# A change to a kernel

A Trainium2 kernel in raw Bass. Each change is traced through the code before it is run; then its result is given, and at the end why.

## The kernel

This version passes the check below. Parts that the changes do not touch are left out, as marked.

~~~python
from contextlib import ExitStack
import numpy as np
import concourse.bass as bass
from concourse import mybir
ALU = mybir.AluOpType
ACT = mybir.ActivationFunctionType
AX = mybir.AxisListType
F32 = mybir.dt.float32
F32R = mybir.dt.float32r
I32 = mybir.dt.int32
BF16 = mybir.dt.bfloat16
P = 128
B, S, D = 4, 512, 256
KD = D // P
TB = S // P
NT = B * TB
UP = 32
RSQRT_MAGIC = 0x5F3759DF
def as32(ap):
    return ap.bitcast(F32)
class Chain:
    def __init__(self, eng, sem):
        self.eng, self.sem, self.n, self.base = eng, sem, 0, 0
    def start(self, base):
        self.n, self.base = 0, base
    def step(self, ins):
        self.n += 1
        ins.then_inc(self.sem, 1)
        self.eng.wait_ge(self.sem, UP + self.base + self.n)
# ... lines 30 to 33 left out
    for _ in range(steps):
# ... lines 35 to 47 left out
class Scope:
    def __init__(self, nc, ctx, tag, sems):
        self.nc, self.ctx, self.tag, self.sems = nc, ctx, tag, sems
    def sb(self, name, shape, dt=F32):
        return self.ctx.enter_context(self.nc.sbuf_tensor(f"{self.tag}_{name}", shape, dt))
    def ps(self, name, shape, dt=F32):
        return self.ctx.enter_context(self.nc.psum_tensor(f"{self.tag}_{name}", shape, dt))
    def sem(self, name):
        return self.sems.of[f"{self.tag}_{name}"]
    def dma_sem(self, name):
        return self.ctx.enter_context(self.nc.semaphore(f"{self.tag}_{name}"))
# ... lines 59 to 65 left out
        last = nc.vector.bn_stats(st[:, i, :], x)
    ch.step(last)
    nc.vector.memset(tmp[:, 0:1], 0.0)
    for i, _ in enumerate(tiles):
        last = nc.vector.bn_aggr(mv[:, i, :], st[:, i, :])
# ... lines 71 to 93 left out
AG = 2 * AH
SA_SEMS = ("split_done", "dve_steps", "xn_ready", "xs_ready", "tp_full", "tp_free_act", "tp_free_dve", "qkv_full",
           "qkv_free", "stacked", "s_full", "max_ready", "exp_ready", "norm_ready", "av_done", "o_free", "y_full",
           "y_added", "v_ready", "later_split", "w_high")
def self_attention(nc, sems, X, ident, later, ctx_dram, w_kv, w_q, x_dram, ln_g, ln_b, q_g, k_g, wqT, wkT, wvT, woT, b_o):
    with ExitStack() as ctx:
        sc = Scope(nc, ctx, "sa", sems)
        w_hi = sc.sb("w_hi", [P, KD, 3 * D], F32R)
        w_lo = sc.sb("w_lo", [P, KD, 3 * D], F32R)
        wo = sc.sb("wo", [P, KD, D])
        g_in = sc.sb("g_in", [P, KD])
# ... lines 105 to 109 left out
        rstd = sc.sb("rstd", [P, NT])
        tmp = sc.sb("tmp", [P, TB * AG])
        xn = sc.sb("xn", [P, TB, D])
        xT = sc.sb("xT", [P, KD, S])
# ... lines 114 to 127 left out
        w_st = prob[:, 0:3, :].rearrange("p a n -> p (a n)").rearrange("p (k n) -> p k n", k=KD)
# ... lines 129 to 135 left out
        loaded, x0_loaded, x_loaded, later_loaded = sc.dma_sem("loaded"), sc.dma_sem("x0_loaded"), sc.dma_sem("x_loaded"), sc.dma_sem("later_loaded")
        later_split = sc.sem("later_split")
        w_high, split_done = sc.sem("w_high"), sc.sem("split_done")
        dve_steps = sc.sem("dve_steps")
        xn_ready, xs_ready = sc.sem("xn_ready"), sc.sem("xs_ready")
        tp_full, tp_free_act, tp_free_dve = sc.sem("tp_full"), sc.sem("tp_free_act"), sc.sem("tp_free_dve")
# ... lines 142 to 145 left out
        y_full, y_added, v_ready = sc.sem("y_full"), sc.sem("y_added"), sc.sem("v_ready")
        N_ST = 3 * AH
        UN = AH * TB
# ... lines 149 to 153 left out
        first = Fills([f for u in sorted(next_fills) for f in next_fills[u]])
        steady = Fills([f for u in range(UN + 3) for f in turns.get(u, []) + next_fills.get(u, [])])
        final = Fills([f for u in range(UN + 3) for f in turns.get(u, [])])
# ... lines 157 to 159 left out
        START = (first, 0, 0, 0)
        block = ctx.enter_context(nc.Block())
        @block.sync
        def _(sp):
# ... lines 164 to 176 left out
            for n in range(3):
                if n > 0:
                    sp.wait_ge(later_split, UP + 2 * n)
                if n < KD:
                    for j in range(2):
                        rows = w_kv[n * P:(n + 1) * P, j * XH * XD:(j + 1) * XH * XD]
# ... lines 183 to 202 left out
        def _(pe):
            def fill(c, f):
# ... lines 205 to 231 left out
            def qkv(i, b):
# ... lines 233 to 235 left out
                for out, c0, n in ((p_qk, 0, 2 * D), (p_v, 2 * D, D)):
                    steps = [(x, w, k) for x, w in ((xh, w_hi), (xh, w_lo), (xl, w_hi)) for k in range(KD)]
# ... lines 238 to 512 left out
XH, XD = 16, 64
# ... lines 514 to 518 left out
XA_SEMS = ("dve_steps", "normed", "ln_normed", "xs_ready", "ls_ready", "bg_full", "bg_act", "rot_ready",
# ... lines 520 to 524 left out
        sc = Scope(nc, ctx, "xw", sems)
# ... lines 526 to 530 left out
def cross_attention(nc, sems, X, ident, weights, ctx_dram, cos, sin, lat_g, lat_b, ctx_g, ctx_b, w_o, b_o):
    with ExitStack() as ctx:
        sc = Scope(nc, ctx, "xa", sems)
        wq, wkv_hi, wkv_lo, cx = weights.wq, weights.wkv_hi, weights.wkv_lo, weights.cx
        wo = sc.sb("wo", [P, XP, D])
        g_in = sc.sb("g_in", [P, 2, KD])
# ... lines 537 to 540 left out
        ones = sc.sb("ones", [P, XD])
        NL = max(CT + TB, NT)
        st = sc.sb("st", [P, NL, 6])
        mv = sc.sb("mv", [P, NL, 2])
        rstd = sc.sb("rstd", [P, NL])
        tmp = sc.sb("tmp", [P, NL])
# ... lines 547 to 559 left out
        spread = sc.sb("spread", [P, 2 * S // P])
# ... lines 561 to 605 left out
        def slot(b, k):
# ... lines 607 to 663 left out
        def _(pe):
            pe.wait_ge(m["pool_steps"], UP + 1)
            def product(out, x, w, halves):
                steps = [(x[i], w[j], k) for i, j in halves for k in range(KD)]
# ... lines 668 to 709 left out
            def scores(b, u):
# ... lines 711 to 714 left out
                for j in range(2):
                    rows = slice(j * XD, (j + 1) * XD)
# ... lines 717 to 853 left out
        def _(dve):
# ... lines 855 to 908 left out
                nc.vector.tensor_tensor(cT_lo[:, :, :], cT[:, :, :], as32(cT_hi[:, :, :]), ALU.subtract).then_inc(m["xs_ready"], 1)
# ... lines 910 to 916 left out
                nc.vector.tensor_tensor(x, p_sum[:, :].rearrange("p (a d) -> p a d", d=D), x, ALU.add).then_inc(m["y_added"], 1)
# ... lines 918 to 926 left out
            def chunk(b, u):
# ... lines 928 to 933 left out
                if c >= 1:
                    if c == 1:
                        dve.wait_ge(m["sum_full"], UP + g - 1)
                        first = ex[:, (u - 1) % 4, :, :]
                    else:
                        dve.wait_ge(m["added"], UP + g * (PC - 1) + c - 1)
                        first = acc[:, p % 2, :, :]
# ... lines 941 to 996 left out
            ch.step(nc.vector.reciprocal(rcp[:, :], p_sum[:, :]))
            divide(b, k)
            for h in range(TB // 2):
                dve.wait_ge(m["y_full"], UP + 2 * b + h + 1)
                t = b * TB + 2 * h
                x = X[:, t:t + 2, :]
                nc.vector.tensor_tensor(x, p_s[:, h, :, 0:D], x, ALU.add).then_inc(m["y_added"], 1)
# ... lines 1004 to 1007 left out
LAT = 128
LP = LH // 2
LG = LH // 4
MASKED = -1e30
KEPT = TB * (TB + 1) // 2 * P
FIRST = [i * (i + 1) // 2 * P for i in range(TB)]
# ... lines 1014 to 1024 stand in the diff
        w_lo = sc.sb("w_lo", [P, KD, D + LAT], F32R)
        u_hi = sc.sb("u_hi", [P, 2 * D], F32R)
        u_lo = sc.sb("u_lo", [P, 2 * D], F32R)
        wo = sc.sb("wo", [P, KD, D])
        g_in = sc.sb("g_in", [P, KD])
        st = sc.sb("st", [P, NT, 6])
        mv = sc.sb("mv", [P, NT, 2])
        rstd = sc.sb("rstd", [P, NT])
        tmp = sc.sb("tmp", [P, NT])
        xn = sc.sb("xn", [P, TB, D])
        xT = sc.sb("xT", [P, KD, S])
        xh = sc.sb("xh", [P, KD, S], F32R)
        xl = sc.sb("xl", [P, KD, S], F32R)
        cT = xT[:, 0, :]
        ch_ = sc.sb("ch", [P, S], F32R)
# ... lines 1040 to 1042 left out
        v_next = xn
# ... lines 1044 to 1049 left out
        nmx = sc.sb("nmx", [P, LH, TB])
        rc = sc.sb("rc", [P, TB, 4])
        prob = sc.sb("prob", [P, NB_P, KEPT])
        pT0 = sc.sb("pT0", [P, 4, 3, S])
        w_st = flat(pT0[:, 0, :, :])[:, 0:KD * (D + LAT)].rearrange("p (k n) -> p k n", k=KD)
        u_st = pT0[:, 1, 0, :]
        pT = [big[:, 0:4 * 3 * S].rearrange("p (h t n) -> p h t n", h=4, t=3), pT0[:, :, :, :]]
# ... lines 1057 to 1062 stand in the diff
        p_s = sc.ps("p_s", [P, NB_S, S])
        p_o = sc.ps("p_o", [P, S])
        m = {n: sc.sem(n) for n in LA_SEMS} | {n: sc.dma_sem(n) for n in LA_DMA_SEMS}
        BANKS = [[(3, 0)], [(2, P), (0, 0)], [(1, 0)]]
        PROJ = [("C", 0), ("Q", 0), ("Q", 1)] + [("KV", i) for i in range(TB)]
        NPJ = len(PROJ)
# ... lines 1069 to 1077 left out
        BANK = {more: {f: i % NB_S for i, f in enumerate(USERS[more])} for more in (False, True)}
        BANK["first"] = {f: i % NB_S for i, f in enumerate(PROJ)}
        assert len(USERS[True]) % NB_S == 0
        turned_rows = [("T", kk) for kk in range(KD)]
        turned_stacks = [("ST", a) for a in range(2 * LP)]
        NORM_AT = {LAG + 9: 0, LAG + 13: 1}
        def fills(more):
            items = []
            for s in range(LH + LAG):
# ... lines 1087 to 1090 left out
                if s in NORM_AT:
                    items += [("N", NORM_AT[s])]
            items += (turned_stacks[0:LP] if more else []) + [("N", 2), ("N", 3)] + (turned_stacks[LP:] if more else [])
            return Fills(items + [("O", 0), ("O", 1)], ("N",))
        first, steady, final = Fills(turned_rows + turned_stacks), fills(True), fills(False)
        def counts(b, more):
            p = steady if more else final
            return p, first.count + b * steady.count, first.act[-1] + b * steady.act[-1], first.dve[-1] + b * steady.dve[-1]
        START = (first, 0, 0, 0)
# ... lines 1100 to 1104 left out
        def _(sp):
            sp.dma_start(w_st[:, :, 0:D], w_q.rearrange("(k p) n -> p k n", p=P)).then_inc(m["loaded"], 16)
            sp.dma_start(w_st[:, :, D:D + LAT], w_dkv.rearrange("(k p) n -> p k n", p=P)).then_inc(m["loaded"], 16)
            sp.dma_start(u_st[:, 0:D], w_uk).then_inc(m["loaded"], 16)
            sp.dma_start(u_st[:, D:2 * D], w_uv).then_inc(m["loaded"], 16)
            with nc.allow_non_contiguous_dma("small vector"):
                sp.dma_start(g_in[:, :], g_dram.rearrange("(k p) -> p k", p=P)).then_inc(m["loaded"], 16)
# ... lines 1112 to 1119 stand in the diff
            nc.gpsimd.memset(v[:, :, :, LD + 1:32], 0.0).then_inc(m["pool_steps"], 1)
            nc.gpsimd.memset(as32(qT[:, :, :]), 0.0).then_inc(m["pool_steps"], 1)
            nc.gpsimd.memset(mask_b[:, :], 0.0).then_inc(m["pool_steps"], 1)
            nc.gpsimd.memset(ident_b[:, :], 0.0).then_inc(m["pool_steps"], 1)
            pool.wait_ge(m["pool_steps"], UP + 5)
            nc.gpsimd.affine_select(out=mask_b[:, :], in_=mask_b[:, :], compare_op=ALU.is_ge, fill=MASKED, base=0,
                                    pattern=[[-1, P]], channel_multiplier=1).then_inc(m["pool_steps"], 1)
            nc.gpsimd.affine_select(out=ident_b[:, :], in_=ident_b[:, :], compare_op=ALU.not_equal, fill=1.0, base=0,
                                    pattern=[[-1, P]], channel_multiplier=1).then_inc(m["pool_steps"], 1)
        @block.tensor
        def _(pe):
            def fill(c, f):
                plan, _, act0, dve0 = c
                n = plan.no[f]
                pe.wait_ge(m["tp_free_act"], UP + act0 + plan.act[max(n - 1, 0)])
                pe.wait_ge(m["tp_free_dve"], UP + dve0 + plan.dve[max(n - 1, 0)])
                return p_tp[:, n % 2, :]
            def emptied(c, f):
                plan, _, act0, dve0 = c
                n = plan.no[f]
                pe.wait_ge(m["tp_free_act"], UP + act0 + plan.act[n + 1])
                pe.wait_ge(m["tp_free_dve"], UP + dve0 + plan.dve[n + 1])
            def turn_rows(c, f, b):
                if f[1] == 0:
                    pe.wait_ge(m["xn_ready"], UP + b + 1)
                bank = fill(c, f)
                for i in range(TB):
                    last = nc.tensor.transpose(bank[:, i * P:(i + 1) * P], xn[:, i, f[1] * P:(f[1] + 1) * P], ident[:, :])
                last.then_inc(m["tp_full"], 1)
            def turn_stack(c, f, b):
# ... lines 1150 to 1155 left out
                last.then_inc(m["tp_full"], 1)
            def project(f, b, bank):
                out = p_s[:, bank, :]
                steps = [(x, w, kk) for x, w in ((xh, w_hi), (xh, w_lo), (xl, w_hi)) for kk in range(KD)]
                if f[0] == "C":
                    pe.wait_ge(m["xs_ready"], UP + b + 1)
# ... lines 1162 to 1176 left out
            def turn_sums(c, g, b):
# ... lines 1178 to 1181 left out
                last.then_inc(m["tp_full"], 1)
            def turn_normed(c, k, b):
                emptied(c, ("N", LG - 1))
                bank = fill(c, ("O", k))
                rows = on[:, :, :, :, :].rearrange("p i g a d -> p i (g a d)")
# ... lines 1187 to 1189 left out
            def attention(b, more):
                c = counts(b, more)
                users = USERS[more]
                def take(f):
                    n = users.index(f)
                    if n >= NB_S:
                        before = users[n - NB_S]
# ... lines 1197 to 1285 left out
        def _(act):
# ... lines 1287 to 1297 left out
            def rows_out(c, b):
                plan, fills0, _, _ = c
                act.wait_ge(m["tp_full"], UP + fills0 + plan.no[("T", 0)] + 1)
                nc.scalar.activation(xT[:, 0, :], p_tp[:, 0, :], ACT.Identity, scale=g_in[:, 0:1]).then_inc(m["tp_free_act"], 1)
# ... lines 1302 to 1376 left out
        def _(dve):
# ... lines 1378 to 1384 left out
            def rows(b):
# ... lines 1386 to 1389 left out
            def rows_out(c):
                plan, fills0, _, _ = c
                dve.wait_ge(m["tp_full"], UP + fills0 + plan.no[("T", 1)] + 1)
                nc.vector.tensor_scalar(xT[:, 1, :], p_tp[:, 1, :], g_in[:, 1:2], None, ALU.mult).then_inc(m["tp_free_dve"], 1)
# ... lines 1394 to 1399 left out
                nc.vector.tensor_tensor(xl[:, :, :], xT[:, :, :], as32(xh[:, :, :]), ALU.subtract).then_inc(m["xs_ready"], 1)
# ... lines 1401 to 1426 left out
            def attention(b, more):
# ... lines 1428 to 1441 left out
                        nc.vector.tensor_copy(pT[h // 4 % 2][:, h % 4, n, c0:S], p_tp[:, plan.bank(("P", h, n)), c0:S]).then_inc(m["tp_free_dve"], 1)
# ... lines 1443 to 1452 left out
                                last = nc.vector.tensor_reduce(nmx[:, s, i:i + 1], p_s[:, BANK[more][("S", s, n)], c0:c0 + nk], AX.X, ALU.max,
                                                               negate=True)
# ... lines 1455 to 1479 left out
                dve.wait_ge(m["y_full"], UP + b + 1)
                dve.wait_ge(m["x2_stored"], 16)
                for i in range(TB):
                    x = flat(tile_of(X, b * TB + i))
                    last = nc.vector.tensor_tensor(x, p_s[:, i // 2, (i % 2) * D:(i % 2 + 1) * D], x, ALU.add)
                last.then_inc(m["y_added"], 1)
                dve.wait_ge(m["y_added"], UP + b + 1)
            ch.start(0)
            rms(0, TB)
            before = ch.n
            rows(0)
            dve.wait_ge(m["loaded"], W_LOADS)
            rows_out(START)
            split_rows(START)
            dve.wait_ge(m["w_high"], UP + 1)
            nc.vector.tensor_tensor(w_lo[:, :, :], w_st, as32(w_hi[:, :, :]), ALU.subtract).then_inc(m["w_split"], 1)
# ... lines 1496 to 1499 left out
            dve.wait_ge(m["pool_steps"], UP + 7)
            stack(0, slice(0, 2))
            for f in turned_stacks:
                stack_out(START, f)
            first_steps, loop_steps = ch.n, ch.n - before - start_extra + LG
            with dve.Fori(0, B - 1) as b:
                ch.start(first_steps + b * loop_steps)
                attention(b, True)
                assert ch.n == loop_steps, (ch.n, loop_steps)
            ch.start(first_steps + (B - 1) * loop_steps)
            attention(B - 1, False)
# ... lines 1511 to 1558 stand in the diff
            with nc.allow_non_contiguous_dma("small vectors"):
# ... lines 1560 to 1601 stand in the diff
            for nb in range(NB):
# ... lines 1603 to 1669 stand in the diff
            xs = [X[:, t, :] for t in range(NT)]
            row_stats(nc, ch, xs, st, mv, tmp)
# ... lines 1672 to 1690 stand in the diff
            for t in range(NT):
                last = nc.vector.max_index(ix[:, t, :], mx[:, t, :], lg[:, t, :])
# ... lines 1693 to 1754 stand in the diff
            last.then_inc(m["final"], 1)
def program(nc, x, w, out, until=9):
    with ExitStack() as ctx:
        X = ctx.enter_context(nc.sbuf_tensor("X", [P, NT, D], F32))
        ident = ctx.enter_context(nc.sbuf_tensor("ident", [P, P], F32))
        id_ready = ctx.enter_context(nc.semaphore("id_ready"))
        stored = ctx.enter_context(nc.semaphore("stored"))
        sems = Semaphores(nc, ctx, [f"{tag}_{n}" for tag, names in (("sa", SA_SEMS), ("xa", XA_SEMS), ("la", LA_SEMS), ("me", ME_SEMS))
                                    for n in names])
        with nc.Block() as block:
            @block.sync
            def _(sp):
                sems.raise_all(sp)
            @block.gpsimd
            def _(pool):
                nc.gpsimd.memset(ident[:, :], 0.0).then_inc(id_ready, 1)
                pool.wait_ge(id_ready, 1)
                nc.gpsimd.affine_select(out=ident[:, :], in_=ident[:, :], compare_op=ALU.not_equal, fill=1.0, base=0,
                                        pattern=[[-1, P]], channel_multiplier=1).then_inc(id_ready, 1)
        shared = ctx.enter_context(ExitStack())
        weights = CrossWeights(nc, shared, sems)
        self_attention(nc, sems, X, ident, weights, w["ctx_1024"], w["L0_xattn_Wkv"], w["L0_xattn_Wq"], x, w["L0_attn_ln_gamma"], w["L0_attn_ln_beta"], w["L0_attn_q_gamma"], w["L0_attn_k_gamma"],
                       w["L0_attn_w_q"], w["L0_attn_w_k"], w["L0_attn_w_v"], w["L0_attn_w_o"], w["L0_attn_b_o"])
        if until >= 2:
            cross_attention(nc, sems, X, ident, weights, w["ctx_1024"], w["L0_xattn_cos"], w["L0_xattn_sin"], w["L0_xattn_ln_lat_g"], w["L0_xattn_ln_lat_b"],
                            w["L0_xattn_ln_ctx_g"], w["L0_xattn_ln_ctx_b"], w["L0_xattn_Wo"],
                            w["L0_xattn_bo"])
# ... lines 1782 to 1791 stand in the diff
            def _(sp):
                sp.dma_start(out.rearrange("b (i p) d -> p (b i) d", p=P), X[:, 0:NT, :]).then_inc(stored, 16)
                sp.wait_ge(stored, 16)
_TRANSPOSED = ("L0_attn_w_q", "L0_attn_w_k", "L0_attn_w_v", "L0_attn_w_o")
def kernel(**inputs):
    import numpy as _np
# ... lines 1798 to 1802 left out
    for name, a in inputs.items():
        a = _np.asarray(a)
        a = _np.ascontiguousarray(a.T if name in _TRANSPOSED else a)
        arrays[f"in_{name}"] = a
        aps[name] = nc.dram_tensor(f"in_{name}", a.shape, _mybir.dt.from_np(a.dtype), kind="ExternalInput").ap()
    out = nc.dram_tensor("out_x", (B, S, D), _mybir.dt.float32, kind="ExternalOutput").ap()
# ... lines 1809 to 1811 left out
~~~

## The check

Each version is built for the chip and then run in the instruction-level simulator with its race detector on. The run must end, and the outputs must be finite and agree with the reference within bounds. A version can fail by a data race, a semaphore race, a deadlock, NaN or inf, wrong values, a read of memory that it has not written, or a refusal by the build. The simulator fills memory that was never written with NaN and refuses most reads of bytes that still belong to an earlier tile.

## Change 1, to the kernel above

~~~diff
--- before.py
+++ after.py
@@ -1014,11 +1014,11 @@
 NB_P = 4
 LAG = 2
 NB_S = 5
-LA_SEMS = ("w_high", "w_split", "u_split", "dve_steps", "pool_steps", "xn_ready", "xs_ready", "tp_full", "tp_free_act", "tp_free_dve",
+LA_SEMS = ("blank_ready", "w_high", "w_split", "u_split", "dve_steps", "pool_steps", "xn_ready", "xs_ready", "tp_full", "tp_free_act", "tp_free_dve",
            "cs_ready", "proj_full", "proj_out", "v_ready", "stacked", "s_full", "max_ready", "exp_ready",
            "av_done", "o_free", "y_full", "y_added")
-LA_DMA_SEMS = ("loaded", "x2_stored")
-def latent_attention(nc, sems, X, ident, x2_dram, g_dram, w_q, w_dkv, w_uk, w_uv, w_o):
+LA_DMA_SEMS = ("loaded", "x2_stored", "rows_blank")
+def latent_attention(nc, sems, X, ident, x2_dram, rows_dram, g_dram, w_q, w_dkv, w_uk, w_uv, w_o):
     with ExitStack() as ctx:
         sc = Scope(nc, ctx, "la", sems)
         w_hi = sc.sb("w_hi", [P, KD, D + LAT], F32R)
@@ -1057,6 +1057,7 @@
         oT = sc.sb("oT", [P, LG, S])
         on = sc.sb("on", [P, TB, LG, 4, LD])
         onT = sc.sb("onT", [P, KD, S])
+        blank = sc.sb("blank", [P, ROW])
         ident_b = sc.sb("ident_b", [P, P], BF16)
         mask_b = sc.sb("mask_b", [P, P], BF16)
         p_tp = sc.ps("p_tp", [P, 2, S])
@@ -1112,8 +1113,13 @@
             sp.dma_start(x2_dram, X[:, :, :]).then_inc(m["x2_stored"], 16)
             sp.wait_ge(m["loaded"], W_LOADS)
             sp.dma_start(wo[:, :, :], w_o.rearrange("(k p) n -> p k n", p=P)).then_inc(m["loaded"], 16)
+            sp.wait_ge(m["blank_ready"], UP + 1)
+            for i in range(SLOT_TILES):
+                sp.dma_start(rows_dram[i * P:(i + 1) * P, :], blank[:, :]).then_inc(m["rows_blank"], 16)
+            sp.wait_ge(m["rows_blank"], 16 * SLOT_TILES)
         @block.gpsimd
         def _(pool):
+            nc.gpsimd.memset(blank[:, :], 0.0).then_inc(m["blank_ready"], 1)
             pool.wait_ge(m["w_high"], UP + 1)
             nc.gpsimd.tensor_tensor(u_lo[:, :], u_st, as32(u_hi[:, :]), ALU.subtract).then_inc(m["u_split"], 1)
             nc.gpsimd.memset(v[:, :, :, LD:LD + 1], 1.0).then_inc(m["pool_steps"], 1)
@@ -1511,48 +1517,68 @@
 NE, EH = 8, 512
 EC = EH // P
 NB = NT // TB
-ME_SEMS = ("dve_steps", "iota_ready", "xn_ready", "tp_full", "tp_free", "ts_ready", "lg_full", "diff_ready",
-           "ediff_ready", "comb_ready", "x2_added", "combT_full", "combT_ready", "w_split", "h_full", "silu_ready", "h_ready",
-           "y_full", "y_added", "final")
-ME_DMA_SEMS = ("loaded", "comb_stored", "stored", "x2_loaded", "w_loaded")
-def experts(nc, sems, X, ident, x2_dram, g_dram, gate_w, w1, w2, comb_dram, out):
+SLOT_TILES = 2 * NT + NE - 1
+ROW = D + 2
+NX = 6
+ME_SEMS = ("dve_steps", "iota_ready", "masks_ready", "xn_ready", "tp_full", "tp_free", "lg_full", "diff_ready",
+           "ediff_ready", "scaled", "copied", "chosen", "ranked", "slots_ready", "tiles_ready", "x2_added", "x_turned", "t_ready", "h_full", "silu_ready",
+           "h_turned", "hT_ready", "y_full", "y_ready", "dest_ready", "final")
+ME_DMA_SEMS = ("loaded", "stored", "x2_loaded", "w_loaded", "scattered")
+def experts(nc, sems, X, ident, x2_dram, rows_dram, g_dram, gate_w, w1, w2, out):
     with ExitStack() as ctx:
         sc = Scope(nc, ctx, "me", sems)
-        T = NT * P
+        N = SLOT_TILES
         g_in = sc.sb("g_in", [P, KD])
         gate = sc.sb("gate", [P, KD, NE])
         st = sc.sb("st", [P, NT, 6])
         mv = sc.sb("mv", [P, NT, 2])
         rstd = sc.sb("rstd", [P, NT])
         tmp = sc.sb("tmp", [P, NT])
-        t_hi = sc.sb("t_hi", [P, KD, T], F32R)
-        t_lo = sc.sb("t_lo", [P, KD, T], F32R)
         lg = sc.sb("lg", [P, NT, NE])
         mx = sc.sb("mx", [P, NT, NE])
         ix = sc.sb("ix", [P, NT, NE], mybir.dt.uint32)
         top = sc.sb("top", [P, NT, 2])
         gt = sc.sb("gt", [P, 3, NT])
         num = sc.sb("num", [P, NE])
+        starts = sc.sb("starts", [P, N])
+        spare = sc.sb("spare", [P, N])
+        before = sc.sb("before", [P, P])
+        ones = sc.sb("ones", [P, P])
+        lower = sc.sb("lower", [P, NE, NE])
         oh = sc.sb("oh", [P, 2, NT, NE])
-        comb = sc.sb("comb", [P, NT, NE])
-        combT = sc.sb("combT", [P, P])
-        w_st = sc.sb("w_st", [P, 2, KD * EH])
-        w_hi = sc.sb("w_hi", [P, 2, 2, KD * EH], F32R)
-        w_lo = sc.sb("w_lo", [P, 2, 2, KD * EH], F32R)
-        cb = sc.sb("cb", [P, 2, T])
-        sg = sc.sb("sg", [P, 2, S])
-        h_hi = sc.sb("h_hi", [P, 2, EC, S], F32R)
-        h_lo = sc.sb("h_lo", [P, 2, EC, S], F32R)
-        xn = cb[:, :, :].rearrange("p a (t d) -> p (a t) d", d=D)
-        tT0 = sc.sb("tT0", [P, KD, S])
-        tT = [tT0, sg]
+        chosen = sc.sb("chosen", [P, NT, NE])
+        place = sc.sb("place", [P, NT, NE])
+        size = sc.sb("size", [P, NE])
+        size_i = sc.sb("size_i", [P, NE], I32)
+        first = sc.sb("first", [P, NE])
+        spread = sc.sb("spread", [P, NE, NE])
+        slot = sc.sb("slot", [P, 2, NT])
+        slot_i = sc.sb("slot_i", [P, 2, NT], I32)
+        reached = sc.sb("reached", [P, N, NE])
+        expert = sc.sb("expert", [P, N])
+        expert_i = sc.sb("expert_i", [P, N], I32)
+        xe = sc.sb("xe", [P, 2, NT, ROW])
+        tT = sc.sb("tT", [P, 2, KD, S])
+        w1s = sc.sb("w1s", [P, NE, KD, EH])
+        w2s = sc.sb("w2s", [P, NE, EC, D])
+        xt = sc.sb("xt", [P, NX, ROW])
+        dest = sc.sb("dest", [P, 4, 1], I32)
+        xT = sc.sb("xT", [P, 2, KD, P])
+        h = sc.sb("h", [P, 2, EH])
+        hT = sc.sb("hT", [P, 2, EH])
+        y = sc.sb("y", [P, 4, D])
         x2 = sc.sb("x2", [P, NT, D])
-        p_h = sc.ps("p_h", [P, 4, S])
-        p_y = sc.ps("p_y", [P, 2, 2, S])
+        y_in = [w1s[:, 0:4, :, :].rearrange("p e k n -> p (e k n)").rearrange("p (t d) -> p t d", d=D),
+                w1s[:, 4:8, :, :].rearrange("p e k n -> p (e k n)").rearrange("p (t d) -> p t d", d=D)]
+        y_dram = nc.dram_tensor("routed", [N * P + 2 * NT * P, D], F32).ap()
+        p_t = sc.ps("p_t", [P, 2, S])
+        p_h = sc.ps("p_h", [P, 2, S])
+        p_ht = sc.ps("p_ht", [P, 2, S])
+        p_y = sc.ps("p_y", [P, 2, S])
         m = {n: sc.sem(n) for n in ME_SEMS} | {n: sc.dma_sem(n) for n in ME_DMA_SEMS}
-        w_loaded = m["w_loaded"]
-        cb_loaded = [sc.dma_sem(f"cb_loaded{i}") for i in range(2)]
-        NC = NB * EC
+        rows_loaded = [sc.dma_sem(f"rows_loaded{i}") for i in range(NX)]
+        y_scattered = [sc.dma_sem(f"y_scattered{i}") for i in range(4)]
+        y_loaded = [sc.dma_sem(f"y_loaded{i}") for i in range(2)]
         block = ctx.enter_context(nc.Block())
         @block.sync
         def _(sp):
@@ -1560,42 +1586,66 @@
                 sp.dma_start(g_in[:, :], g_dram.rearrange("(k p) -> p k", p=P)).then_inc(m["loaded"], 16)
                 sp.dma_start(gate[:, :, :], gate_w.rearrange("(k p) n -> p k n", p=P)).then_inc(m["loaded"], 16)
             sp.dma_start(x2[:, :, :], x2_dram).then_inc(m["x2_loaded"], 16)
-            sp.wait_ge(m["combT_ready"], UP + 1)
-            sp.dma_start(comb_dram.rearrange("e (t n) -> t e n", n=P), combT[:, :]).then_inc(m["comb_stored"], 16)
-            sp.wait_ge(m["comb_stored"], 16)
-            with sp.Fori(0, NE // 2) as ep:
-                for j in range(2):
-                    sp.wait_ge(m["h_ready"], UP + ep * 2 * NC - (1 - j) * NC)
-                    sp.dma_start(cb[:, j, :], comb_dram[bass.ds(2 * ep + j, 1), :].broadcast_to([P, T])).then_inc(cb_loaded[j], 16)
+            for e in range(NE):
+                sp.dma_start(w1s[:, e, :, :], w1[e].rearrange("(k p) n -> p k n", p=P)).then_inc(m["w_loaded"], 16)
+                sp.dma_start(w2s[:, e, :, :], w2[e].rearrange("(k p) n -> p k n", p=P)).then_inc(m["w_loaded"], 16)
+            sp.wait_ge(m["scattered"], 16 * 2 * NT)
+            for i in range(N):
+                if i >= NX:
+                    sp.wait_ge(m["x_turned"], UP + i - NX + 1)
+                    sp.wait_ge(m["dest_ready"], UP + i - NX + 1)
+                    sp.wait_ge(m["y_ready"], UP + i - NX + 1)
+                sp.dma_start(xt[:, i % NX, :], rows_dram[i * P:(i + 1) * P, :]).then_inc(rows_loaded[i % NX], 16)
+            sp.wait_ge(m["h_full"], UP + N)
+            for i in range(4):
+                sp.wait_ge(y_scattered[i], 16 * len(range(i, N, 4)))
+            for j in range(2):
+                sp.dma_start(y_in[j], y_dram[(N + j * NT) * P:(N + (j + 1) * NT) * P, :].rearrange("(t p) d -> p t d", p=P)).then_inc(y_loaded[j], 16)
             sp.wait_ge(m["final"], UP + 1)
             sp.dma_start(out.rearrange("b (i p) d -> p (b i) d", p=P), X[:, 0:NT, :]).then_inc(m["stored"], 16)
             sp.wait_ge(m["stored"], 16)
         @block.gpsimd
         def _(pool):
             nc.gpsimd.iota(num[:, :], [[1, NE]], base=0, channel_multiplier=0, allow_small_or_imprecise_dtypes=True).then_inc(m["iota_ready"], 1)
-            with pool.Fori(0, NE) as e:
-                pool.wait_ge(m["w_split"], UP + e)
-                pool.dma_start(w_st[:, 0, :].rearrange("p (k n) -> p k n", k=KD),
-                               w1[bass.ds(e, 1), :, :].rearrange("e (k p) n -> p (e k) n", p=P)).then_inc(w_loaded, 16)
-                pool.dma_start(w_st[:, 1, :].rearrange("p (k n) -> p k n", k=EC),
-                               w2[bass.ds(e, 1), :, :].rearrange("e (k p) n -> p (e k) n", p=P)).then_inc(w_loaded, 16)
+            nc.gpsimd.iota(starts[:, :], [[P, N]], base=0, channel_multiplier=0, allow_small_or_imprecise_dtypes=True).then_inc(m["iota_ready"], 1)
+            nc.gpsimd.iota(spare[:, :], [[P, N]], base=0, channel_multiplier=1, allow_small_or_imprecise_dtypes=True).then_inc(m["iota_ready"], 1)
+            for j in range(2):
+                nc.gpsimd.iota(xe[:, j, :, D], [[P, NT]], base=(N + j * NT) * P, channel_multiplier=1, allow_small_or_imprecise_dtypes=True)\
+                    .then_inc(m["iota_ready"], 1)
+            nc.gpsimd.memset(ones[:, :], 1.0).then_inc(m["masks_ready"], 1)
+            nc.gpsimd.memset(before[:, :], 1.0).then_inc(m["masks_ready"], 1)
+            pool.wait_ge(m["masks_ready"], UP + 2)
+            nc.gpsimd.affine_select(out=before[:, :], in_=before[:, :], compare_op=ALU.is_ge, fill=0.0, base=-1,
+                                    pattern=[[1, P]], channel_multiplier=-1).then_inc(m["masks_ready"], 1)
+            pool.wait_ge(m["iota_ready"], UP + 5)
+            pool.wait_ge(m["slots_ready"], UP + 1)
+            pool.wait_ge(m["copied"], UP + NT)
+            for t in range(NT):
+                for j in range(2):
+                    pool.indirect_dma_start(rows_dram[:, :], bass.IndirectOffsetOnAxis(ap=slot_i[:, j, t:t + 1], axis=0),
+                                            xe[:, j, t, :], None).then_inc(m["scattered"], 16)
+            for i in range(N):
+                pool.wait_ge(m["y_ready"], UP + i + 1)
+                pool.wait_ge(m["dest_ready"], UP + i + 1)
+                pool.indirect_dma_start(y_dram[:, :], bass.IndirectOffsetOnAxis(ap=dest[:, i % 4, :], axis=0),
+                                        y[:, i % 4, :], None).then_inc(y_scattered[i % 4], 16)
         @block.tensor
         def _(pe):
             pe.wait_ge(m["loaded"], 32)
             def turn(nb):
                 pe.wait_ge(m["xn_ready"], UP + nb + 1)
                 for k in range(KD):
-                    if nb > 1:
-                        pe.wait_ge(m["tp_free"], UP + KD * (nb - 2) + k + 1)
+                    if nb > 0:
+                        pe.wait_ge(m["tp_free"], UP + KD * (nb - 1) + k + 1)
                     for i in range(TB):
-                        last = nc.tensor.transpose(p_y[:, nb % 2, k, i * P:(i + 1) * P], xn[:, nb * TB + i, k * P:(k + 1) * P], ident[:, :])
+                        last = nc.tensor.transpose(p_t[:, k, i * P:(i + 1) * P], xe[:, 0, nb * TB + i, k * P:(k + 1) * P], ident[:, :])
                     last.then_inc(m["tp_full"], 1)
             def logits(nb):
                 pe.wait_ge(m["tp_free"], UP + KD * (nb + 1))
                 for i in range(TB):
                     t = nb * TB + i
                     for k in range(KD):
-                        last = nc.tensor.matmul(p_h[:, 2, t * NE:(t + 1) * NE], tT[nb % 2][:, k, i * P:(i + 1) * P], gate[:, k, :],
+                        last = nc.tensor.matmul(p_h[:, 0, t * NE:(t + 1) * NE], tT[:, nb % 2, k, i * P:(i + 1) * P], gate[:, k, :],
                                                 start=(k == 0), stop=(k == KD - 1))
                 last.then_inc(m["lg_full"], 1)
             turn(0)
@@ -1603,67 +1653,104 @@
                 if nb + 1 < NB:
                     turn(nb + 1)
                 logits(nb)
-            pe.wait_ge(m["comb_ready"], UP + 1)
-            nc.tensor.transpose(p_h[:, 3, 0:P], comb[:, :, :].rearrange("p t e -> p (t e)"), ident[:, :]).then_inc(m["combT_full"], 1)
-            pe.wait_ge(m["combT_ready"], UP + 1)
-            pe.wait_ge(m["ts_ready"], UP + NB)
-            def weights(j):
-                return [w[:, j, 0, :].rearrange("p (k n) -> p k n", k=KD) for w in (w_hi, w_lo)], \
-                       [w[:, j, 1, :].rearrange("p (k n) -> p k n", k=EC) for w in (w_hi, w_lo)]
-            def hidden(ep, j, nb, c):
-                (w1h, w1l), _ = weights(j)
-                r = nb * EC + c
-                pe.wait_ge(m["silu_ready"], UP + ep * 2 * NC + j * NC + r - 3)
-                steps = [(w, x, k) for w, x in ((w1h, t_hi), (w1l, t_hi), (w1h, t_lo)) for k in range(KD)]
-                for n, (w, x, k) in enumerate(steps):
-                    last = nc.tensor.matmul(p_h[:, r % 4, :], w[:, k, c * P:(c + 1) * P], x[:, k, nb * S:(nb + 1) * S],
-                                            start=(n == 0), stop=(n == len(steps) - 1))
+            pe.wait_ge(m["masks_ready"], UP + 3)
+            pe.wait_ge(m["chosen"], UP + 1)
+            rows = chosen[:, :, :].rearrange("p t e -> p (t e)")
+            nc.tensor.matmul(p_y[:, 0, 0:NT * NE], before[:, :], rows, start=True, stop=False)
+            for d in range(1, NT):
+                nc.tensor.matmul(p_y[:, 0, d * NE:NT * NE], ones[:, :], rows[:, 0:(NT - d) * NE], start=False, stop=(d == NT - 1))
+            for t in range(NT):
+                last = nc.tensor.matmul(p_y[:, 1, 0:NE], ones[:, :], rows[:, t * NE:(t + 1) * NE], start=(t == 0), stop=(t == NT - 1))
+            last.then_inc(m["ranked"], 1)
+            def turn_rows(i):
+                pe.wait_ge(rows_loaded[i % NX], 16 * (i // NX + 1))
+                if i >= 2:
+                    pe.wait_ge(m["t_ready"], UP + i - 1)
+                for k in range(KD):
+                    last = nc.tensor.transpose(p_t[:, i % 2, k * P:(k + 1) * P], xt[:, i % NX, k * P:(k + 1) * P], ident[:, :])
+                last.then_inc(m["x_turned"], 1)
+            def hidden(i):
+                e = pe.value_load(expert_i[0:1, i:i + 1], min_val=0, max_val=NE - 1)
+                pe.wait_ge(m["t_ready"], UP + i + 1)
+                if i >= 2:
+                    pe.wait_ge(m["silu_ready"], UP + i - 1)
+                for k in range(KD):
+                    last = nc.tensor.matmul(p_h[:, i % 2, :], xT[:, i % 2, k, :], w1s[:, bass.ds(e, 1), k, :].rearrange("p e n -> p (e n)"),
+                                            start=(k == 0), stop=(k == KD - 1))
                 last.then_inc(m["h_full"], 1)
-            def back(ep, j, nb):
-                _, (w2h, w2l) = weights(j)
-                blocks = ep * 2 * NB + j * NB + nb
-                pe.wait_ge(m["h_ready"], UP + blocks * EC + EC)
-                pe.wait_ge(m["y_added"], UP + blocks - 1)
-                for i in range(TB):
-                    steps = [(x, w, c) for c in range(EC) for x, w in ((h_hi, w2h), (h_hi, w2l), (h_lo, w2h))]
-                    for n, (x, w, c) in enumerate(steps):
-                        last = nc.tensor.matmul(p_y[:, nb % 2, i // 2, (i % 2) * D:(i % 2 + 1) * D], x[:, nb % 2, c, i * P:(i + 1) * P],
-                                                w[:, c, :], start=(n == 0), stop=(n == len(steps) - 1))
+                return e
+            def turn_hidden(i):
+                pe.wait_ge(m["silu_ready"], UP + i + 1)
+                if i >= 2:
+                    pe.wait_ge(m["hT_ready"], UP + i - 1)
+                for c in range(EC):
+                    last = nc.tensor.transpose(p_ht[:, i % 2, c * P:(c + 1) * P], h[:, i % 2, c * P:(c + 1) * P], ident[:, :])
+                last.then_inc(m["h_turned"], 1)
+            def back(i, e):
+                pe.wait_ge(m["hT_ready"], UP + i + 1)
+                if i >= 2:
+                    pe.wait_ge(m["y_ready"], UP + i - 1)
+                for c in range(EC):
+                    last = nc.tensor.matmul(p_y[:, i % 2, 0:D], hT[:, i % 2, c * P:(c + 1) * P], w2s[:, bass.ds(e, 1), c, :].rearrange("p e n -> p (e n)"),
+                                            start=(c == 0), stop=(c == EC - 1))
                 last.then_inc(m["y_full"], 1)
-            def pair(ep, first):
-                for n in range(2 * NB):
-                    j, nb = divmod(n, NB)
-                    if nb == 0:
-                        pe.wait_ge(m["w_split"], UP + 2 * ep + j + 1)
-                    for c in range(EC):
-                        hidden(ep, j, nb, c)
-                    if n > 0:
-                        back(ep, *divmod(n - 1, NB))
-                    elif not first:
-                        back(ep - 1, 1, NB - 1)
-            pair(0, True)
-            with pe.Fori(1, NE // 2) as ep:
-                pair(ep, False)
-            back(NE // 2 - 1, 1, NB - 1)
+            pe.wait_ge(m["tiles_ready"], UP + 1)
+            pe.wait_ge(m["w_loaded"], 16 * 2 * NE)
+            turn_rows(0)
+            e = [hidden(0)]
+            turn_rows(1)
+            for i in range(N):
+                if i + 1 < N:
+                    e.append(hidden(i + 1))
+                turn_hidden(i)
+                if i > 0:
+                    back(i - 1, e[i - 1])
+                if i + 2 < N:
+                    turn_rows(i + 2)
+            back(N - 1, e[N - 1])
         @block.scalar
         def _(act):
             act.wait_ge(m["loaded"], 32)
+            act.wait_ge(m["scaled"], UP + 1)
             for nb in range(NB):
                 if nb > 1:
                     act.wait_ge(m["lg_full"], UP + nb - 1)
-                    act.wait_ge(m["ts_ready"], UP + nb - 1)
                 for k in range(KD):
                     act.wait_ge(m["tp_full"], UP + KD * nb + k + 1)
-                    nc.scalar.activation(tT[nb % 2][:, k, :], p_y[:, nb % 2, k, :], ACT.Identity, scale=g_in[:, k:k + 1]).then_inc(m["tp_free"], 1)
+                    nc.scalar.activation(tT[:, nb % 2, k, :], p_t[:, k, :], ACT.Identity, scale=g_in[:, k:k + 1]).then_inc(m["tp_free"], 1)
+            for t in range(NT):
+                nc.scalar.activation(xe[:, 1, t, 0:D], X[:, t, :], ACT.Copy, scale=rstd[:, t:t + 1]).then_inc(m["copied"], 1)
             act.wait_ge(m["diff_ready"], UP + 1)
             nc.scalar.activation(gt[:, 2, :], gt[:, 1, :], ACT.Exp).then_inc(m["ediff_ready"], 1)
-            act.wait_ge(m["combT_full"], UP + 1)
-            nc.scalar.activation(combT[:, :], p_h[:, 3, 0:P], ACT.Copy).then_inc(m["combT_ready"], 1)
-            with act.Fori(0, NE // 2) as ep:
-                for r in range(2 * NC):
-                    act.wait_ge(m["h_full"], UP + ep * 2 * NC + r + 1)
-                    act.wait_ge(m["h_ready"], UP + ep * 2 * NC + r - 1)
-                    nc.scalar.activation(sg[:, r % 2, :], p_h[:, r % 4, :], ACT.Silu).then_inc(m["silu_ready"], 1)
+            def rows_out(i):
+                act.wait_ge(m["x_turned"], UP + i + 1)
+                if i >= 2:
+                    act.wait_ge(m["h_full"], UP + i - 1)
+                for k in range(KD):
+                    last = nc.scalar.activation(xT[:, i % 2, k, :], p_t[:, i % 2, k * P:(k + 1) * P], ACT.Identity, scale=g_in[:, k:k + 1])
+                last.then_inc(m["t_ready"], 1)
+            def hidden_out(i):
+                act.wait_ge(m["h_full"], UP + i + 1)
+                if i >= 2:
+                    act.wait_ge(m["h_turned"], UP + i - 1)
+                nc.scalar.activation(h[:, i % 2, :], p_h[:, i % 2, :], ACT.Silu).then_inc(m["silu_ready"], 1)
+            def back_out(i):
+                act.wait_ge(m["y_full"], UP + i + 1)
+                act.wait_ge(m["dest_ready"], UP + i + 1)
+                if i >= 4:
+                    act.wait_ge(y_scattered[i % 4], 16 * (i // 4))
+                nc.scalar.activation(y[:, i % 4, :], p_y[:, i % 2, 0:D], ACT.Copy, scale=xt[:, i % NX, D + 1:D + 2]).then_inc(m["y_ready"], 1)
+            rows_out(0)
+            hidden_out(0)
+            rows_out(1)
+            for i in range(N):
+                if i + 1 < N:
+                    hidden_out(i + 1)
+                if i > 0:
+                    back_out(i - 1)
+                if i + 2 < N:
+                    rows_out(i + 2)
+            back_out(N - 1)
         @block.vector
         def _(dve):
             ch = Chain(dve, m["dve_steps"])
@@ -1672,19 +1759,19 @@
             ch.step(nc.vector.tensor_tensor(tmp[:, :], mv[:, :, 0], mv[:, :, 0], ALU.mult))
             ch.step(nc.vector.scalar_tensor_tensor(mv[:, :, 1], mv[:, :, 1], 1e-6, tmp[:, :], ALU.add, ALU.add))
             newton_rsqrt(nc, ch, rstd[:, :], mv[:, :, 1], tmp[:, :], None)
+            nc.vector.memset(tmp[:, 0:1], 0.0).then_inc(m["scaled"], 1)
             for t in range(NT):
-                last = nc.vector.tensor_scalar(xn[:, t, :], xs[t], rstd[:, t:t + 1], None, ALU.mult)
+                last = nc.vector.tensor_scalar(xe[:, 0, t, 0:D], xs[t], rstd[:, t:t + 1], None, ALU.mult)
                 if t % TB == TB - 1:
                     last.then_inc(m["xn_ready"], 1)
-            for nb in range(NB):
-                dve.wait_ge(m["tp_free"], UP + KD * (nb + 1))
-                c = slice(nb * S, (nb + 1) * S)
-                ch.step(nc.vector.tensor_copy(t_hi[:, :, c], tT[nb % 2][:, :, :]))
-                nc.vector.tensor_tensor(t_lo[:, :, c], tT[nb % 2][:, :, :], as32(t_hi[:, :, c]), ALU.subtract).then_inc(m["ts_ready"], 1)
             dve.wait_ge(m["x2_loaded"], 16)
-            dve.wait_ge(m["iota_ready"], UP + 1)
+            dve.wait_ge(m["copied"], UP + NT)
+            nc.vector.tensor_tensor(X[:, :, :], X[:, :, :], x2[:, :, :], ALU.add).then_inc(m["x2_added"], 1)
+            dve.wait_ge(m["iota_ready"], UP + 5)
+            nc.vector.tensor_tensor(lower[:, :, :], num[:, :].unsqueeze(2).broadcast_to([P, NE, NE]),
+                                    num[:, :].unsqueeze(1).broadcast_to([P, NE, NE]), ALU.is_gt)
             dve.wait_ge(m["lg_full"], UP + NB)
-            ch.step(nc.vector.tensor_copy(lg[:, :, :], p_h[:, 2, 0:NT * NE].rearrange("p (t e) -> p t e", e=NE)))
+            ch.step(nc.vector.tensor_copy(lg[:, :, :], p_h[:, 0, 0:NT * NE].rearrange("p (t e) -> p t e", e=NE)))
             for t in range(NT):
                 last = nc.vector.max(mx[:, t, :], lg[:, t, :])
             ch.step(last)
@@ -1693,62 +1780,52 @@
             nc.vector.tensor_tensor(gt[:, 1, :], mx[:, :, 1], mx[:, :, 0], ALU.subtract).then_inc(m["diff_ready"], 1)
             ch.step(nc.vector.memset(tmp[:, :], 0.0))
             ch.step(nc.vector.tensor_copy(top[:, :, :], ix[:, :, 0:2]))
-            dve.wait_ge(m["ediff_ready"], UP + 1)
-            ch.step(nc.vector.tensor_scalar_add(tmp[:, :], gt[:, 2, :], 1.0))
-            ch.step(nc.vector.reciprocal(gt[:, 0, :], tmp[:, :]))
-            nc.vector.tensor_tensor(gt[:, 1, :], gt[:, 2, :], gt[:, 0, :], ALU.mult)
             for j in range(2):
                 last = nc.vector.tensor_tensor(oh[:, j, :, :], num[:, :].unsqueeze(1).broadcast_to([P, NT, NE]),
                                                top[:, :, j:j + 1].broadcast_to([P, NT, NE]), ALU.is_equal)
             ch.step(last)
+            nc.vector.tensor_tensor(chosen[:, :, :], oh[:, 0, :, :], oh[:, 1, :, :], ALU.add).then_inc(m["chosen"], 1)
+            dve.wait_ge(m["ediff_ready"], UP + 1)
+            ch.step(nc.vector.tensor_scalar_add(tmp[:, :], gt[:, 2, :], 1.0))
+            ch.step(nc.vector.reciprocal(gt[:, 0, :], tmp[:, :]))
+            nc.vector.tensor_copy(xe[:, 0, :, D + 1], gt[:, 0, :])
+            nc.vector.tensor_tensor(xe[:, 1, :, D + 1], gt[:, 2, :], gt[:, 0, :], ALU.mult)
+            dve.wait_ge(m["ranked"], UP + 1)
+            ch.step(nc.vector.tensor_scalar(size_i[:, :], p_y[:, 1, 0:NE], float(P - 1), None, ALU.add))
+            ch.step(nc.vector.tensor_scalar(size_i[:, :], size_i[:, :], P.bit_length() - 1, None, ALU.arith_shift_right))
+            ch.step(nc.vector.tensor_scalar(size[:, :], size_i[:, :], 1.0, float(P), ALU.max, ALU.mult))
+            ch.step(nc.vector.tensor_tensor(spread[:, :, :], lower[:, :, :], size[:, :].unsqueeze(1).broadcast_to([P, NE, NE]), ALU.mult))
+            ch.step(nc.vector.tensor_reduce(first[:, :], spread[:, :, :], AX.X, ALU.add))
+            ch.step(nc.vector.tensor_tensor(place[:, :, :], p_y[:, 0, 0:NT * NE].rearrange("p (t e) -> p t e", e=NE),
+                                            first[:, :].unsqueeze(1).broadcast_to([P, NT, NE]), ALU.add))
             for j in range(2):
-                last = nc.vector.tensor_tensor(oh[:, j, :, :], oh[:, j, :, :], gt[:, j, :].unsqueeze(2).broadcast_to([P, NT, NE]), ALU.mult)
+                last = nc.vector.tensor_tensor(oh[:, j, :, :], oh[:, j, :, :], place[:, :, :], ALU.mult)
             ch.step(last)
-            nc.vector.tensor_tensor(comb[:, :, :], oh[:, 0, :, :], oh[:, 1, :, :], ALU.add).then_inc(m["comb_ready"], 1)
-            def split_weights(e, ep, j):
-                dve.wait_ge(w_loaded, 32 * (e + 1))
-                dve.wait_ge(m["y_full"], UP + ep * 2 * NB - (1 - j) * NB)
-                ch.step(nc.vector.tensor_copy(w_hi[:, j, :, :], w_st[:, :, :]))
-                nc.vector.tensor_tensor(w_lo[:, j, :, :], w_st[:, :, :], as32(w_hi[:, j, :, :]), ALU.subtract).then_inc(m["w_split"], 1)
-            def add(ep, j, nb):
-                dve.wait_ge(m["y_full"], UP + ep * 2 * NB + j * NB + nb + 1)
-                xb = X[:, nb * TB:(nb + 1) * TB, :]
-                nc.vector.tensor_tensor(xb, p_y[:, nb % 2, :, :].rearrange("p a (c d) -> p (a c) d", d=D), xb, ALU.add).then_inc(m["y_added"], 1)
-            def pair(ep, first, more):
-                for j in range(2):
-                    dve.wait_ge(cb_loaded[j], 16 * ep + 16)
-                    for nb in range(NB):
-                        for c in range(EC):
-                            r = j * NC + nb * EC + c
-                            dve.wait_ge(m["silu_ready"], UP + ep * 2 * NC + r + 1)
-                            s = sg[:, r % 2, :]
-                            ch.step(nc.vector.tensor_tensor(s, s, cb[:, j, nb * S:(nb + 1) * S], ALU.mult))
-                            dve.wait_ge(m["y_full"], UP + ep * 2 * NB + j * NB + nb - 1)
-                            ch.step(nc.vector.tensor_copy(h_hi[:, nb % 2, c, :], s))
-                            nc.vector.tensor_tensor(h_lo[:, nb % 2, c, :], s, as32(h_hi[:, nb % 2, c, :]), ALU.subtract).then_inc(m["h_ready"], 1)
-                            dve.wait_ge(m["h_ready"], UP + ep * 2 * NC + r + 1)
-                        if nb > 0:
-                            add(ep, j, nb - 1)
-                        elif j > 0:
-                            add(ep, j - 1, NB - 1)
-                        elif not first:
-                            add(ep - 1, 1, NB - 1)
-                        if nb == 1 and (j == 0 or more):
-                            split_weights(2 * ep + j + 1, ep + j, 1 - j)
-            split_weights(0, 0, 0)
-            nc.vector.tensor_tensor(X[:, :, :], X[:, :, :], x2[:, :, :], ALU.add).then_inc(m["x2_added"], 1)
+            ch.step(nc.vector.tensor_reduce(slot[:, :, :], oh[:, :, :, :], AX.X, ALU.add))
+            nc.vector.tensor_copy(slot_i[:, :, :], slot[:, :, :]).then_inc(m["slots_ready"], 1)
+            ch.step(nc.vector.tensor_tensor(reached[:, :, :], starts[:, :].unsqueeze(2).broadcast_to([P, N, NE]),
+                                            first[:, :].unsqueeze(1).broadcast_to([P, N, NE]), ALU.is_ge))
+            ch.step(nc.vector.tensor_reduce(expert[:, :], reached[:, :, :], AX.X, ALU.add))
+            nc.vector.tensor_scalar(expert_i[:, :], expert[:, :], 1.0, None, ALU.subtract).then_inc(m["tiles_ready"], 1)
+            def routes(i):
+                dve.wait_ge(rows_loaded[i % NX], 16 * (i // NX + 1))
+                if i >= 4:
+                    dve.wait_ge(y_scattered[i % 4], 16 * (i // 4))
+                    dve.wait_ge(m["y_ready"], UP + i - 3)
+                nc.vector.tensor_tensor(dest[:, i % 4, :], xt[:, i % NX, D:D + 1], spare[:, i:i + 1], ALU.max).then_inc(m["dest_ready"], 1)
+            def hidden_turned(i):
+                dve.wait_ge(m["h_turned"], UP + i + 1)
+                if i >= 2:
+                    dve.wait_ge(m["y_full"], UP + i - 1)
+                nc.vector.tensor_copy(hT[:, i % 2, :], p_ht[:, i % 2, :]).then_inc(m["hT_ready"], 1)
+            for i in range(N):
+                routes(i)
+                hidden_turned(i)
+            dve.wait_ge(y_loaded[0], 16)
             dve.wait_ge(m["x2_added"], UP + 1)
-            START = ch.n
-            pair(0, True, True)
-            STEPS = ch.n - START
-            with dve.Fori(1, NE // 2 - 1) as ep:
-                ch.start(START + ep * STEPS)
-                pair(ep, False, True)
-                assert ch.n == STEPS, (ch.n, STEPS)
-            ch.start(START + (NE // 2 - 1) * STEPS)
-            pair(NE // 2 - 1, False, False)
-            add(NE // 2 - 1, 1, NB - 1)
-            dve.wait_ge(m["y_added"], UP + NE * NB)
+            ch.step(nc.vector.tensor_tensor(X[:, :, :], X[:, :, :], y_in[0], ALU.add))
+            dve.wait_ge(y_loaded[1], 16)
+            ch.step(nc.vector.tensor_tensor(X[:, :, :], X[:, :, :], y_in[1], ALU.add))
             layer_norm_stats(nc, ch, xs, st, mv, rstd, tmp, 1e-5)
             for t in range(NT):
                 last = nc.vector.tensor_scalar(xs[t], xs[t], mv[:, t, 0:1], rstd[:, t:t + 1], ALU.subtract, ALU.mult)
@@ -1782,10 +1859,10 @@
         shared.close()
         if until >= 3:
             x2_dram = nc.dram_tensor("x2", [P, NT, D], F32).ap()
-            latent_attention(nc, sems, X, ident, x2_dram, w["L0_ffn_g1"], w["L0_ffn_Wq"], w["L0_ffn_Wdkv"], w["L0_ffn_Wuk"], w["L0_ffn_Wuv"], w["L0_ffn_Wo"])
+            rows_dram = nc.dram_tensor("rows", [SLOT_TILES * P, ROW], F32).ap()
+            latent_attention(nc, sems, X, ident, x2_dram, rows_dram, w["L0_ffn_g1"], w["L0_ffn_Wq"], w["L0_ffn_Wdkv"], w["L0_ffn_Wuk"], w["L0_ffn_Wuv"], w["L0_ffn_Wo"])
         if until >= 4:
-            comb_dram = nc.dram_tensor("comb", [NE, NT * P], F32).ap()
-            experts(nc, sems, X, ident, x2_dram, w["L0_ffn_g2"], w["L0_ffn_gate_w"], w["L0_ffn_w1"], w["L0_ffn_w2"], comb_dram, out)
+            experts(nc, sems, X, ident, x2_dram, rows_dram, w["L0_ffn_g2"], w["L0_ffn_gate_w"], w["L0_ffn_w1"], w["L0_ffn_w2"], out)
             return
         with nc.Block() as block:
             @block.sync
~~~

### Trace

1. Inventory, in diff order.
- LA lists: adds `blank_ready`, `rows_blank` and parameter `rows_dram`.
- LA buffers: adds `blank` [128, 258].
- LA sync and pool: one memset and 39 stores zero `rows_dram`.
- ME constants: `SLOT_TILES` = 39, `ROW` = 258, `NX` = 6, with new semaphore lists.
- ME buffers: adds `xe`, `w1s`, `w2s`, `xt`, `dest`, `h`, `hT`, `y`, the routing tables and DRAM `routed`. PSUM becomes `p_t`, `p_h`, `p_ht`, `p_y`, two banks each.
- ME sync: resident weights, 39 row loads, two result loads into `y_in` (over `w1s`).
- ME pool: iotas, masks, 32 row scatters, 39 result scatters.
- ME tensor: turns, logits, rank matmuls, a pipeline over 39 tiles.
- ME scalar and vector: evacuations, routing arithmetic, final adds.
- `program`: `rows_dram` replaces `comb_dram`.

2. Space. `xe` is 33024 bytes, `w1s` and `w2s` 32768 each, `x2` 16384, `X` 16384, `tT` 8192, `xt` 6192, and `h`, `hT`, `y` 4096 each. With `reached` and the small tables this is about 165 KB of roughly 208 KiB. LA grows by 1032 bytes; its total cannot be formed. PSUM: 4 × 2 banks is exactly 8.

3. Are all rows of `rows_dram` written before any load? The memset increments `blank_ready` and sync waits `UP + 1`. The 39 stores each write 128 rows, and `wait_ge(m["rows_blank"], 16 * SLOT_TILES)` waits for 624, the full total, so no partial count is trusted. The scatters come in a later block.

4. Can routing exceed 39 tiles? There are 16 × 128 × 2 = 4096 choices. Each expert takes max(1, ceil(n/128)) tiles. The sum of ceilings is at most floor((4096 + 8·127)/128) = 39. With k empty experts the bound is k + 32 + (7 − k) = 39, so the table suffices.

5. Ranks. `before` keeps 1 where i − p − 1 ≥ 0, so before[p, i] = 1 for p < i, an exclusive prefix. The first matmul starts all 128 columns of bank 0. For d = 1, `rows[:, 0:120]` adds to columns 8:128; for d = 15, `rows[:, 0:8]` adds to 120:128. Tile t therefore receives every tile t' < t. Only one `start=True` hits bank 0 in this group, and the totals use bank 1, so no group clears another's written bits. `ranked` sits on the last matmul; the Trainium skill (TensorE) states that matmuls complete in program order.

6. Slots. A count of 500 gives 627, shifted right by 7 gives 4, times 128 gives 512. `lower[e, e']` is e > e', hence `first` is the exclusive sum. `place` plus the one-hot reduction gives unique slots. `reached` counts the starts at or above `first`; sizes are at least 128, so count − 1 is in 0..7, including trailing spare tiles. Every result here that a later vector operation reads is covered by a `ch.step` before that read. `lower` itself has no increment, but several stepped operations with waits follow before its read.

7. Are all 258 columns of `xe` written before scattering? Vector writes 0:256 for j = 0 and scalar for j = 1 (`copied` to `UP + NT`). The iotas write column 256 (`iota_ready` to `UP + 5`), and vector writes column 257 for both j before `slots_ready`. Pool waits for all three. Scalar reads `rstd` only after `scaled`, issued after the chained Newton steps. `X` is changed by the `x2` addition only after `copied`, so the copies read the old value.

8. Early PSUM reuse. `turn(1)` bank k waits `tp_free` to `UP + k + 1`, the evacuation of block 0's bank k; `turn(3)` waits `UP + 4 + k + 1`. Scalar refills `tT[nb % 2]` after `lg_full` of nb − 2. PE has waited for all `tp_free` before `turn_rows(0)`. Vector's read of logits in `p_h` bank 0 and of both `p_y` banks precedes `tiles_ready`, which PE awaits before the tiles.

9. Tile pipeline at i = 0, 10, 38.
- Load 10 uses slot 4 and waits `UP + 5` on `x_turned`, `dest_ready`, `y_ready`: all three readers of tile 4 are done. `rows_loaded[4]` is awaited at 32, and load 4 had already landed, so the count has one source.
- `turn_rows(10)` waits `t_ready` 9 (tile 8 evacuated). `rows_out(10)` waits `h_full` 9. `hidden(10)` waits `silu_ready` 9. `hidden_out(10)` waits `h_turned` 9. `turn_hidden(10)` waits `hT_ready` 9. The vector copy waits `y_full` 9. `back(10)` waits `y_ready` 9. Each names tile 8, the previous holder of the parity.
- `back_out(10)` uses `y` slot 2 and waits `y_scattered[2]` ≥ 32, scatters 2 and 6. `routes(10)` has the same wait before rewriting `dest` slot 2, and also waits for `y_ready` 7.
- Tile 38 uses `xt` slot 2 at 16·7 = 112; its loads are 2, 8, ..., 38, seven of them.

10. Is there a cycle? PE iteration i needs `t_ready` i + 2 for `hidden(i+1)`, which scalar issued in its iteration i − 1. `back(i-1)` needs `hT_ready` i, which vector gives after `routes(i-1)`, dependent on tile i − 5 being scattered. That needs `back_out(i-5)`, far earlier in scalar order. `turn_rows(i+2)` needs load i + 2, hence tile i − 4's `y_ready`, also earlier. At i = 0 nothing waits backwards. Pool's scatter i needs only `y_ready` and `dest_ready`. Every wait points to earlier work.

11. Destinations. Filler rows have column 256 = 0, so `max` with `spare` gives i·128 + p, below 4992. Real rows carry 4992 or more, which beats `spare`. All indices are distinct, satisfying the scatter rule of the Trainium skill (DMA), and the 4096 real rows fill the whole region read later. Filler values are zero, not NaN.

12. `y_in` aliases `w1s`: 4·2·512 = 4096 = 16·256 elements per half. Sync waits `h_full` to `UP + N`, so every reader of `w1s` is complete, and then the full totals 16·10, 16·10, 16·10, 16·9 of `y_scattered`. These totals close the DRAM read too.

13. Operands. DMA never touches PSUM; pool touches only SBUF. Vector and scalar read one PSUM tensor each, and no narrow PSUM write exists. `xT[:, i % 2, k, :]` is [d, token] against `w1s` [d, hidden]; `hT` chunks are [hidden, token] against `w2s` chunks. Expected shapes result, with N of 512 and 256. `scale=` as a [P, 1] pointer is legal for ACTIVATE.

14. Builder-dependent points: 39 `value_load` results stay in list `e`, and `rearrange("p e n -> p (e n)")` merges a size-one dimension at a runtime offset. The Trainium skill does not say how many registers are available; nothing printed shows a limit being crossed.

15. Weighing. No race, unmet wait or arithmetic error was found. The riskiest new access is loading results over `w1s`, closed by `sp.wait_ge(m["h_full"], UP + N)`. The remaining exposure is a build refusal over registers. The forecast is a pass.

Verdict before the run: it passes the check (chance of passing: 77 in 100).

### Result

The version passed the check. It also gave the right result on a Trainium2 chip.

## Why change 1 passed

A near version failed with a semaphore race:

~~~text
SemaphoreRace: DVE (I-18438) waits for semaphore $213 me_rows_loaded >= 16, which can be met by SP (I-15027) (incremented it to 16) and also by SP (I-15032) (incremented it to 96): on hardware the wait may pass after either.
~~~

From that version to this one (the hunks that bear on the fault; 5 others are left out):

~~~diff
--- before.py
+++ after.py
@@ -1524,5 +1524,5 @@
            "ediff_ready", "scaled", "copied", "chosen", "ranked", "slots_ready", "tiles_ready", "x2_added", "x_turned", "t_ready", "h_full", "silu_ready",
            "h_turned", "hT_ready", "y_full", "y_ready", "dest_ready", "final")
-ME_DMA_SEMS = ("loaded", "stored", "x2_loaded", "w_loaded", "scattered", "rows_loaded", "y_scattered", "y_loaded")
+ME_DMA_SEMS = ("loaded", "stored", "x2_loaded", "w_loaded", "scattered")
 def experts(nc, sems, X, ident, x2_dram, rows_dram, g_dram, gate_w, w1, w2, out):
     with ExitStack() as ctx:
@@ -1576,4 +1577,7 @@
         p_y = sc.ps("p_y", [P, 2, S])
         m = {n: sc.sem(n) for n in ME_SEMS} | {n: sc.dma_sem(n) for n in ME_DMA_SEMS}
+        rows_loaded = [sc.dma_sem(f"rows_loaded{i}") for i in range(NX)]
+        y_scattered = [sc.dma_sem(f"y_scattered{i}") for i in range(4)]
+        y_loaded = [sc.dma_sem(f"y_loaded{i}") for i in range(2)]
         block = ctx.enter_context(nc.Block())
         @block.sync
@@ -1592,9 +1596,10 @@
                     sp.wait_ge(m["dest_ready"], UP + i - NX + 1)
                     sp.wait_ge(m["y_ready"], UP + i - NX + 1)
-                sp.dma_start(xt[:, i % NX, :], rows_dram[i * P:(i + 1) * P, :]).then_inc(m["rows_loaded"], 16)
+                sp.dma_start(xt[:, i % NX, :], rows_dram[i * P:(i + 1) * P, :]).then_inc(rows_loaded[i % NX], 16)
             sp.wait_ge(m["h_full"], UP + N)
-            sp.wait_ge(m["y_scattered"], 16 * N)
+            for i in range(4):
+                sp.wait_ge(y_scattered[i], 16 * len(range(i, N, 4)))
             for j in range(2):
-                sp.dma_start(y_in[j], y_dram[1 + j * NT * P:1 + (j + 1) * NT * P, :].rearrange("(t p) d -> p t d", p=P)).then_inc(m["y_loaded"], 16)
+                sp.dma_start(y_in[j], y_dram[(N + j * NT) * P:(N + (j + 1) * NT) * P, :].rearrange("(t p) d -> p t d", p=P)).then_inc(y_loaded[j], 16)
             sp.wait_ge(m["final"], UP + 1)
             sp.dma_start(out.rearrange("b (i p) d -> p (b i) d", p=P), X[:, 0:NT, :]).then_inc(m["stored"], 16)
@@ -1623,5 +1629,5 @@
                 pool.wait_ge(m["dest_ready"], UP + i + 1)
                 pool.indirect_dma_start(y_dram[:, :], bass.IndirectOffsetOnAxis(ap=dest[:, i % 4, :], axis=0),
-                                        y[:, i % 4, :], None).then_inc(m["y_scattered"], 16)
+                                        y[:, i % 4, :], None).then_inc(y_scattered[i % 4], 16)
         @block.tensor
         def _(pe):
@@ -1658,5 +1664,5 @@
             last.then_inc(m["ranked"], 1)
             def turn_rows(i):
-                pe.wait_ge(m["rows_loaded"], 16 * (i + 1))
+                pe.wait_ge(rows_loaded[i % NX], 16 * (i // NX + 1))
                 if i >= 2:
                     pe.wait_ge(m["t_ready"], UP + i - 1)
@@ -1733,5 +1739,5 @@
                 act.wait_ge(m["dest_ready"], UP + i + 1)
                 if i >= 4:
-                    act.wait_ge(m["y_scattered"], 16 * (i - 3))
+                    act.wait_ge(y_scattered[i % 4], 16 * (i // 4))
                 nc.scalar.activation(y[:, i % 4, :], p_y[:, i % 2, 0:D], ACT.Copy, scale=xt[:, i % NX, D + 1:D + 2]).then_inc(m["y_ready"], 1)
             rows_out(0)
@@ -1803,9 +1809,9 @@
             nc.vector.tensor_scalar(expert_i[:, :], expert[:, :], 1.0, None, ALU.subtract).then_inc(m["tiles_ready"], 1)
             def routes(i):
-                dve.wait_ge(m["rows_loaded"], 16 * (i + 1))
+                dve.wait_ge(rows_loaded[i % NX], 16 * (i // NX + 1))
                 if i >= 4:
-                    dve.wait_ge(m["y_scattered"], 16 * (i - 3))
+                    dve.wait_ge(y_scattered[i % 4], 16 * (i // 4))
                     dve.wait_ge(m["y_ready"], UP + i - 3)
-                nc.vector.tensor_copy(dest[:, i % 4, :], xt[:, i % NX, D:D + 1]).then_inc(m["dest_ready"], 1)
+                nc.vector.tensor_tensor(dest[:, i % 4, :], xt[:, i % NX, D:D + 1], spare[:, i:i + 1], ALU.max).then_inc(m["dest_ready"], 1)
             def hidden_turned(i):
                 dve.wait_ge(m["h_turned"], UP + i + 1)
@@ -1816,8 +1822,8 @@
                 routes(i)
                 hidden_turned(i)
-            dve.wait_ge(m["y_loaded"], 16)
+            dve.wait_ge(y_loaded[0], 16)
             dve.wait_ge(m["x2_added"], UP + 1)
             ch.step(nc.vector.tensor_tensor(X[:, :, :], X[:, :, :], y_in[0], ALU.add))
-            dve.wait_ge(m["y_loaded"], 32)
+            dve.wait_ge(y_loaded[1], 16)
             ch.step(nc.vector.tensor_tensor(X[:, :, :], X[:, :, :], y_in[1], ALU.add))
             layer_norm_stats(nc, ch, xs, st, mv, rstd, tmp, 1e-5)
~~~

The easiest place to break is the row ring: sync issues six loads, i = 0 to 5, before any slot wait. The near version put all of them on one semaphore, and vector waited `dve.wait_ge(m["rows_loaded"], 16 * (i + 1))`. The message says the wait for 16 can be met by SP (I-15027), which raised it to 16, and by SP (I-15032), which raised it to 96. Since 96 = 6 × 16, those are likely loads 0 and 5. The DMA skill page gives the rule: two DMAs in flight on one semaphore can fill each other's counts, so each in-flight slot needs its own.

Here `rows_loaded[i % NX]` does that. Load 6 reuses slot 0 only after `x_turned`, `dest_ready` and `y_ready` reach `UP + 1`. PE and vector have then both passed their waits for load 0, so only load 6 can raise the slot to 32.

The result ring has the same form. Scatter i waits for `y_ready` and `dest_ready` of tile i, which scalar and vector give only after their waits for scatter i - 4 on `y_scattered[i % 4]`. The two final loads use separate `y_loaded[j]`. The message names only `me_rows_loaded`; a fault on the old shared `y_scattered` or `y_loaded` is likely, not run. `scattered` and `w_loaded` stay shared, but are awaited only at their full totals.

The trace in hindsight. The forecast was right. Step 9 decided it: slot 4 is awaited at 32 after load 4 has landed, "so the count has one source". Slot 2 ends at 112 after seven loads, and `y_scattered[2]` at 32 covers scatters 2 and 6. Step 12's totals, 160, 160, 160 and 144, recount correctly.

Step 6 is false where it says "`reached` counts the starts at or above `first`": the reduction runs over experts, so for each start it counts the experts whose `first` is at or below it. Its range 0 to 7 after the subtraction holds.

Step 7 leaned on the left-out Newton lines. The result settles step 14's doubt about 39 `value_load` results and the dynamic slice, and step 2's unformed total for the latent stage: the version builds.

To carry over. When a change keeps several DMAs in flight through a ring and waits for each one, check that every slot has its own semaphore and that a slot's next DMA is issued only after all waits on its previous one have passed, or after the previous one's full count has arrived. A shared semaphore is sound where only the full total is awaited.
